# A change to a kernel

A Trainium2 kernel in Tile for eight cores. Each change is traced through the code before it is run; then its result is given, and at the end why.

## The inputs

From the reference program:

~~~python
kernel_name = 'mk_seq_preln_d2_jaxref_r8_3d6d4e'
~~~

The reference program's inputs, by name, type and shape, before any split over the cores:

~~~text
L0_attn_x: bfloat16 [1, 2048, 128]
L0_attn_w_qkv: bfloat16 [384, 128]
L0_attn_w_proj: bfloat16 [128, 128]
L0_attn_q_norm_w: bfloat16 [8]
L0_attn_k_norm_w: bfloat16 [8]
L0_ffn_w_freq_real: bfloat16 [128, 128]
L0_ffn_w_freq_imag: bfloat16 [128, 128]
L0_ffn_bias: bfloat16 [128]
L1_attn_Wq: bfloat16 [128, 128]
L1_attn_bq: bfloat16 [128]
L1_attn_Wk: bfloat16 [128, 128]
L1_attn_bk: bfloat16 [128]
L1_attn_Wv: bfloat16 [128, 128]
L1_attn_bv: bfloat16 [128]
L1_attn_Wo: bfloat16 [128, 128]
L1_attn_bo: bfloat16 [128]
L1_attn_stdp: bfloat16 [16]
L1_ffn_Wq: bfloat16 [128, 2560]
L1_ffn_Wkv: bfloat16 [128, 5120]
L1_ffn_Ws: bfloat16 [128, 40]
L1_ffn_Wd: bfloat16 [128, 40]
L1_ffn_Wo: bfloat16 [64, 640]
~~~

## The kernel

This version passes the check below.

~~~python
import numpy as np
import ml_dtypes
import concourse.bass as bass
from concourse import mybir
from concourse.ap import AP
F32 = mybir.dt.float32
BF = mybir.dt.bfloat16
F16 = mybir.dt.float16
ALU = mybir.AluOpType
ACTF = mybir.ActivationFunctionType
AX = mybir.AxisListType
GROUPS = [list(range(8))]
NEG = -30000.0
CORE = ("core_a", "core_b", "hbm")
def input_shard_spec():
    return {
        "L1_ffn_Wq": (None, CORE),
    }
def bc(ap, shape):
    return ap.to_broadcast(list(shape))
def kernel(tc, ins, outs):
    nc = tc.nc
    out = outs[0]
    ins = {k: v[:] for k, v in ins.items()}
    V, S, G, T, SP = nc.vector, nc.scalar, nc.gpsimd, nc.tensor, nc.sync
    PE_ONLY = {mybir.EngineType.PE}
    S.preload_act_table_set("natural_log_exp_and_others")
    x = ins["L0_attn_x"]
    ident_np = np.eye(128, dtype=np.float32)
    maskT_np = np.where(np.arange(128)[:, None] > np.arange(128)[None, :], NEG, 0.0)
    cst_np = np.concatenate([ident_np, maskT_np, maskT_np.T], 1).astype(ml_dtypes.bfloat16)
    t = np.arange(2048, dtype=np.float32)
    fr = (32.0 ** (-np.arange(0, 8, 2, dtype=np.float32) / 8)).astype(np.float32)
    ang = (t[:, None] * fr[None]).astype(np.float32)
    c_, s_ = np.cos(ang), np.sin(ang)
    cs_np = np.concatenate([c_, c_, s_, s_], 1).astype(np.float32).reshape(16, 128, 16).transpose(1, 0, 2).copy()
    n = np.arange(128)
    th = 2 * np.pi * ((n[:, None] * n[None]) % 128) / 128
    blk = np.kron(np.eye(16), np.ones((8, 8)))
    c0_np = np.cos(th)
    c0_np[0, :] = 0.0
    dft_np = np.concatenate([np.cos(th), np.sin(th), blk, ident_np, c0_np, ident_np - 1.0 / 128], 1).astype(np.float32)
    perm_np = np.zeros((48, 112), np.float32)
    for g in range(4):
        for d in range(8):
            perm_np[g * 8 + d, g * 8 + d] = 1.0
            perm_np[g * 8 + d, 32 + g * 8 + d] = 1.0
            perm_np[g * 8 + (d + 4) % 8, 64 + g * 8 + d] = -1.0 if d < 4 else 1.0
    for d in range(16):
        perm_np[32 + d, 96 + d] = 1.0
    perm_np[0:16, 32:96] *= 8.0 ** -0.5
    cst_d = nc.inline_tensor(cst_np, "k_cst")
    cs_d = nc.inline_tensor(cs_np, "k_cs")
    dft_d = nc.inline_tensor(dft_np, "k_dft")
    perm_d = nc.inline_tensor(perm_np, "k_perm")
    sel_np = np.zeros((128, 2), np.float32)
    sel_np[64, 0] = 1.0
    sel_np[65, 1] = 1.0
    sel_d = nc.inline_tensor(sel_np, "k_sel")
    pid = SP.partition_id()
    with tc.sbuf_pool(name="cp", bufs=1) as cp, tc.sbuf_pool(name="wk", bufs=2) as wk:
        xs = cp.tile([128, 16, 128], BF, name="xs")
        xv = x[0].rearrange("(t p) d -> p t d", p=128)
        w3 = cp.tile([48, 128], BF, name="w3")
        cst = cp.tile([128, 384], BF, name="cst")
        perm = cp.tile([48, 112], F32, name="perm")
        cs_sb = cp.tile([128, 16, 16], F32, name="cs_sb")
        wcol = cp.tile([48, 1], BF, name="wcol")
        sel = cp.tile([128, 2], F32, name="sel")
        wq3 = ins["L0_attn_w_qkv"].rearrange("(s r) d -> s r d", s=3)
        qn_, kn_ = ins["L0_attn_q_norm_w"], ins["L0_attn_k_norm_w"]
        S.dma_start(out=xs[:, 0:4, :], in_=xv[:, 0:4, :])
        S.dma_start(out=cst[:], in_=cst_d[:])
        S.dma_start(out=perm[:], in_=perm_d[:])
        for s in range(3):
            SP.dma_start(out=w3[16 * s:16 * s + 16, :], in_=wq3[s, bass.ds(pid * 16, 16), :])
        SP.dma_start(out=wcol[0:16, :], in_=AP(qn_.tensor, 0, [[0, 2], [1, 8], [1, 1]]))
        SP.dma_start(out=wcol[16:32, :], in_=AP(kn_.tensor, 0, [[0, 2], [1, 8], [1, 1]]))
        S.dma_start(out=xs[:, 4:8, :], in_=xv[:, 4:8, :])
        SP.dma_start(out=cs_sb[:], in_=cs_d[:])
        for c in range(2, 4):
            S.dma_start(out=xs[:, 4 * c:4 * c + 4, :], in_=xv[:, 4 * c:4 * c + 4, :])
        SP.dma_start(out=sel[:], in_=sel_d[:])
        dft = cp.tile([128, 768], F32, name="dft")
        SP.dma_start(out=dft[:], in_=dft_d[:])
        sq = {}
        for nm in ["L0_ffn_w_freq_real", "L0_ffn_w_freq_imag", "L0_attn_w_proj", "L1_attn_Wo"]:
            sq[nm] = cp.tile([128, 128], BF, name=nm)
            SP.dma_start(out=sq[nm][:], in_=ins[nm][:, :])
        kvqw = cp.tile([128, 3, 128], BF, name="kvqw")
        for i, nm in enumerate(["L1_attn_Wk", "L1_attn_Wv", "L1_attn_Wq"]):
            SP.dma_start(out=kvqw[:, i, :], in_=ins[nm][:, :])
        bia = cp.tile([128, 5, 128], BF, name="bia")
        for i, nm in enumerate(["L0_ffn_bias", "L1_attn_bk", "L1_attn_bv", "L1_attn_bq", "L1_attn_bo"]):
            SP.dma_start(out=bia[:, i, :], in_=ins[nm].partition_broadcast(128))
        stdb = cp.tile([128, 1], BF, name="stdb")
        std = ins["L1_attn_stdp"]
        SP.dma_start(out=stdb[:], in_=AP(std.tensor, 0, [[1, 16], [0, 8], [1, 1]]))
        xo = cp.tile([128, 2, 128], BF, name="xo")
        SP.dma_start(out=xo[:], in_=x[0][bass.ds(pid * 256, 256), :].rearrange("(p a) d -> p a d", a=2))
        wcf = cp.tile([128, 960], BF, name="wcf")
        SP.dma_start(out=wcf[:, 0:320], in_=ins["L1_ffn_Wkv"][:, bass.ds(pid * 320, 320)])
        SP.dma_start(out=wcf[:, 320:640], in_=ins["L1_ffn_Wq"][:, :])
        SP.dma_start(out=wcf[:, 640:960], in_=ins["L1_ffn_Wkv"][:, bass.ds(pid * 320 + 2560, 320)])
        wgb = cp.tile([128, 80], BF, name="wgb")
        SP.dma_start(out=wgb[:, 0:40], in_=ins["L1_ffn_Wd"][:, :])
        SP.dma_start(out=wgb[:, 40:80], in_=ins["L1_ffn_Ws"][:, :])
        wos = cp.tile([128, 3, 128], BF, name="wos")
        G.memset(wos[:], 0.0)
        wo5 = ins["L1_ffn_Wo"].rearrange("d (e m) -> d e m", e=5)
        SP.dma_start(out=wos[0:64, :, :], in_=wo5[:, 0:5:2, :])
        SP.dma_start(out=wos[64:128, 0:2, :], in_=wo5[:, 1:4:2, :])
        ident = cst[:, 0:128]
        maskT = cst[:, 128:256]
        maskq = cst[:, 256:384]
        blkm = dft[:, 256:384]
        identf = dft[:, 384:512]
        QT = cp.tile([128, 2048], F16, name="QT")
        KT = [cp.tile([128, 2048], F16, name=f"KT{h}") for h in range(2)]
        stg = cp.tile([128, 16, 4, 32], F16, name="stg")
        va = cp.tile([128, 16, 2, 20], BF, name="va")
        mc = [cp.tile([128, 128], F16, name=f"mc{i}") for i in range(3)]
        for tl in (QT, KT[0], KT[1]):
            V.memset(tl[:], 0.0)
        G.memset(va[:], 1.0)
        for i in range(3):
            G.memset(mc[i][:], 0.0)
        ident16 = cp.tile([128, 128], F16, name="ident16")[:]
        V.tensor_copy(ident16, ident)
        epsc = cp.tile([128, 3], F32, name="epsc")
        G.memset(epsc[:, 0:1], 1e-5)
        G.memset(epsc[:, 1:2], 1e-6)
        G.memset(epsc[:, 2:3], 1.0)
        wpT = cp.tile([128, 128], F32, name="wpT")
        woT = cp.tile([128, 128], F32, name="woT")
        kvqT = cp.tile([128, 384], F32, name="kvqT")
        Mf = cp.tile([128, 128], F32, name="Mf")
        wg = cp.tile([128, 80], F32, name="wg")
        wgc = cp.tile([128, 80], F32, name="wgc")
        OT = cp.tile([16, 2048], F32, name="OT")
        with tc.psum_pool(name="psA", bufs=1) as ps, tc.manual_schedule(engines=PE_ONLY):
            def mtile(dtype=F32):
                return ps.tile([128, 1024 if dtype == F32 else 2048], dtype, name="M", tag="M", bufs=2)
            def xtile(dtype=F32):
                return ps.tile([128, 512 if dtype == F32 else 1024], dtype, name="X", tag="X", bufs=2)
            def misc(dtype=F32):
                return ps.tile([128, 512 if dtype == F32 else 1024], dtype, name="Z", tag="Z", bufs=1)
            accb = ps.tile([128, 2, 4, 2, 32], F32, name="accA", tag="acc", bufs=1)
            wm = cp.tile([48, 1], F32, name="wm")
            V.reduce_sum(wm[:], w3[:], axis=AX.X)
            V.tensor_scalar(wm[:], wm[:], 1.0 / 128, None, ALU.mult)
            wc = cp.tile([48, 128], F32, name="wc")
            V.tensor_scalar(wc[:], w3[:], wm[:], None, ALU.subtract)
            wcw = cp.tile([48, 128], F32, name="wcw")
            G.tensor_scalar(wcw[0:32, :], wc[0:32, :], wcol[0:32, :], None, ALU.mult)
            def weights_T():
                pw = misc()
                T.matmul(pw[:, 0:32], wc[:], perm[:, 0:32], start=True, stop=True)
                T.matmul(pw[:, 32:96], wcw[0:32, :], perm[0:32, 32:96], start=True, stop=True)
                T.matmul(pw[:, 96:112], wc[:], perm[:, 96:112], start=True, stop=True)
                V.tensor_copy(wcT[:, 0, :], pw[:, 0:112])
                V.tensor_tensor(wcT[:, 1, :], pw[:, 0:112], wcT[:, 0, :], ALU.subtract)
            wcT = cp.tile([128, 2, 112], F16, name="wcT")
            xT = cp.tile([128, 2048], BF, name="xT")
            ve = cp.tile([128, 16], F32, name="ve")
            rst = cp.tile([128, 16], F32, name="rst")
            def prep_x(c):
                pt = mtile(BF)
                for i in range(4):
                    T.transpose(pt[:, i * 128:(i + 1) * 128], xs[:, 4 * c + i, :], ident)
                S.copy(xT[:, c * 512:(c + 1) * 512], pt[:, 0:512])
                st = wk.tile([128, 4, 6], F32, name="st")
                mv = wk.tile([128, 4, 2], F32, name="mv")
                for i in range(4):
                    V.bn_stats(st[:, i, :], xs[:, 4 * c + i, :])
                    V.bn_aggr(mv[:, i, :], st[:, i, :])
                cv = ve[:, 4 * c:4 * c + 4]
                G.tensor_scalar(cv, mv[:, :, 1], 1e-5, None, ALU.add)
            def prep_z(c):
                cv = ve[:, 4 * c:4 * c + 4]
                z = xtile()
                zv = z[:, 0:448].rearrange("p (t f) -> p t f", t=4)
                for i in range(4):
                    tok = xT[:, (4 * c + i) * 128:(4 * c + i + 1) * 128]
                    for k in range(2):
                        T.matmul(zv[:, i, :], tok, wcT[:, k, :], start=(k == 0), stop=(k == 1))
                sqv = wk.tile([128, 4, 32], F32, name="sqv")
                S.activation(sqv[:], zv[:, :, 0:32], ACTF.Square)
                ss = wk.tile([128, 4, 4], F32, name="ss")
                V.tensor_reduce(ss[:], sqv[:].rearrange("p t (g d) -> p t g d", d=8), AX.X, ALU.add)
                ee = wk.tile([128, 4], F32, name="ee")
                G.tensor_scalar(ee[:], cv, 1e-6, None, ALU.mult)
                uu = wk.tile([128, 5, 4], F32, name="uu")
                V.scalar_tensor_tensor(uu[:, 0:4, :], ss[:], 0.125, bc(ee[:].unsqueeze(2), [128, 4, 4]), ALU.mult, ALU.add)
                G.tensor_copy(uu[:, 4, :], cv)
                S.activation(uu[:], uu[:], ACTF.Ln)
                rr = wk.tile([128, 5, 4], F32, name="rr")
                S.activation(rr[:], uu[:], ACTF.Exp, scale=-0.5)
                m1 = wk.tile([128, 4, 4, 8], F32, name="m1")
                m2 = wk.tile([128, 4, 4, 8], F32, name="m2")
                csl = cs_sb[:, 4 * c:4 * c + 4, :].unsqueeze(2)
                V.tensor_tensor(m1[:], zv[:, :, 32:64].rearrange("p t (g d) -> p t g d", d=8),
                                bc(csl[:, :, :, 0:8], [128, 4, 4, 8]), ALU.mult)
                V.tensor_tensor(m2[:], zv[:, :, 64:96].rearrange("p t (g d) -> p t g d", d=8),
                                bc(csl[:, :, :, 8:16], [128, 4, 4, 8]), ALU.mult)
                V.tensor_tensor(m1[:], m1[:], m2[:], ALU.add)
                qn = wk.tile([128, 4, 4, 8], F32, name="qn")
                V.tensor_tensor(qn[:], m1[:], bc(rr[:, 0:4, :].unsqueeze(3), [128, 4, 4, 8]), ALU.mult)
                sg4 = stg[:, 4 * c:4 * c + 4]
                V.tensor_copy(sg4[:, :, :, 0:8], qn[:])
                V.tensor_tensor(sg4[:, :, :, 24:32], qn[:], sg4[:, :, :, 0:8], ALU.subtract)
                G.tensor_copy(sg4[:, :, 0:2, 16:24], sg4[:, :, 0:2, 0:8])
                V.tensor_copy(sg4[:, :, 2:4, 8:16], sg4[:, :, 2:4, 0:8])
                G.tensor_copy(sg4[:, :, 0:2, 8:16], sg4[:, :, 0:2, 24:32])
                V.tensor_copy(sg4[:, :, 2:4, 16:24], sg4[:, :, 2:4, 24:32])
                vf = wk.tile([128, 4, 2, 8], F32, name="vf")
                V.tensor_tensor(vf[:], zv[:, :, 96:112].rearrange("p t (h d) -> p t h d", h=2),
                                bc(rr[:, 4, :].unsqueeze(2).unsqueeze(3), [128, 4, 2, 8]), ALU.mult)
                G.tensor_copy(va[:, 4 * c:4 * c + 4, :, 0:8], vf[:])
                G.tensor_tensor(va[:, 4 * c:4 * c + 4, :, 9:17], vf[:], va[:, 4 * c:4 * c + 4, :, 0:8], ALU.subtract)
            def prep_t(c):
                pt2 = mtile(F16)
                for i in range(4):
                    T.transpose(pt2[:, i * 128:(i + 1) * 128], stg[:, 4 * c + i].rearrange("p g f -> p (g f)"), ident16)
                cc = slice(c * 512, (c + 1) * 512)
                V.tensor_copy(QT[0:64, cc], pt2[0:64, 0:512])
                S.copy(KT[0][0:32, cc], pt2[64:96, 0:512])
                S.copy(KT[1][32:64, cc], pt2[96:128, 0:512])
            prep_x(0)
            prep_x(1)
            weights_T()
            prep_z(0)
            prep_x(2)
            prep_z(1)
            prep_x(3)
            prep_t(0)
            prep_z(2)
            prep_z(3)
            for h in range(2):
                G.tensor_scalar(KT[h][64:96, :], KT[h][64:96, :], sel[64:96, h:h + 1], None, ALU.add)
            prep_t(1)
            def tr_w(dst, src, scale=None):
                pt = misc(BF if src.dtype == BF else F32)
                T.transpose(pt[:, 0:128], src, ident if src.dtype == BF else identf)
                if scale is None:
                    S.copy(dst, pt[:, 0:128])
                else:
                    S.activation(dst, pt[:, 0:128], ACTF.Copy, scale=scale)
            sg1 = cp.tile([128, 1], F32, name="sg1")
            wr = cp.tile([128, 3, 128], F32, name="wr")
            uv = cp.tile([128, 2, 128], F32, name="uv")
            kvqf = cp.tile([128, 3, 128], F32, name="kvqf")
            kvqm = cp.tile([128, 3], F32, name="kvqm")
            Cc, Sc, C0 = dft[:, 0:128], dft[:, 128:256], dft[:, 512:640]
            def side0():
                G.tensor_copy(wr[:, 0, :], sq["L0_ffn_w_freq_real"][:])
                G.tensor_copy(wr[:, 1, :], sq["L0_ffn_w_freq_imag"][:])
                G.tensor_scalar(wr[:, 2, :], wr[:, 0, :], -1.0, None, ALU.mult)
                G.tensor_copy(wg[:], wgb[:])
                G.tensor_copy(sg1[:], stdb[:])
                S.activation(sg1[:], sg1[:], ACTF.Exp, scale=-1.0)
                G.tensor_scalar(sg1[:], sg1[:], 1.0, None, ALU.add)
                V.reciprocal(sg1[:], sg1[:])
                V.tensor_reduce(kvqm[:], kvqw[:], AX.X, ALU.add)
                G.tensor_scalar(kvqm[:], kvqm[:], 1.0 / 128, None, ALU.mult)
                G.tensor_tensor(kvqf[:], kvqw[:], bc(kvqm[:].unsqueeze(2), [128, 3, 128]), ALU.subtract)
                tr_w(wpT[:], sq["L0_attn_w_proj"][:])
            def side1():
                pu = misc()
                T.matmul(pu[:, 0:128], wr[:, 0, :], C0, start=True, stop=False)
                T.matmul(pu[:, 0:128], wr[:, 1, :], Sc, start=False, stop=True)
                T.matmul(pu[:, 128:256], wr[:, 1, :], C0, start=True, stop=False)
                T.matmul(pu[:, 128:256], wr[:, 2, :], Sc, start=False, stop=True)
                S.copy(uv[:, 0, :], pu[:, 0:128])
                S.activation(uv[:, 1, :], pu[:, 128:256], ACTF.Copy, scale=-1.0)
            def side2():
                pm = misc()
                T.matmul(pm[:, 0:128], uv[:, 0, :], Cc, start=True, stop=False)
                T.matmul(pm[:, 0:128], uv[:, 1, :], Sc, start=False, stop=True)
                S.activation(Mf[:], pm[:, 0:128], ACTF.Copy, scale=1.0 / 128)
            def side3():
                pg = misc()
                T.matmul(pg[:, 0:80], dft[:, 640:768], wg[:], start=True, stop=True)
                S.copy(wgc[:], pg[:, 0:80])
            sides = [side0, side1, side2, side3,
                     lambda: tr_w(kvqT[:, 0:128], kvqf[:, 0, :]),
                     lambda: tr_w(kvqT[:, 128:256], kvqf[:, 1, :]),
                     lambda: tr_w(kvqT[:, 256:384], kvqf[:, 2, :]),
                     lambda: tr_w(woT[:], sq["L1_attn_Wo"][:], sg1[:])]
            order = [0, 1, 2, 3, 4, 5, 6, 7] + list(range(15, 7, -1))
            def max_units(i, qt):
                nk = (qt + 1) * 128
                m = mc[i % 3]
                units = []
                qsl = QT[:, qt * 128:(qt + 1) * 128]
                two = nk > 1024
                mx = wk.tile([128, 2, 2], F32, name="mx") if two else None
                def scores(o, h, k0, k1):
                    for kk in range(k0, k1, 512):
                        ke = min(kk + 512, k1)
                        T.matmul(o[:, kk - k0:ke - k0], qsl, KT[h][:, kk:ke], start=True, stop=True)
                        if ke == nk:
                            T.matmul(o[:, ke - 128 - k0:ke - k0], ident, maskq, start=False, stop=True, skip_group_check=True)
                def both(k0, k1, dst, neg):
                    def f():
                        p = mtile()
                        for h in range(2):
                            scores(p[:, h * 512:(h + 1) * 512], h, k0, k1)
                        V.tensor_reduce(dst, p[:].rearrange("p (h k) -> p h k", h=2)[:, :, 0:k1 - k0], AX.X, ALU.max, negate=neg)
                    return (f, 2 * (k1 - k0) * 1.04e-3 + 0.07)
                def one(h, k0, k1, dst, neg):
                    def f():
                        p = mtile()
                        scores(p, h, k0, k1)
                        V.tensor_reduce(dst, p[:, 0:k1 - k0], AX.X, ALU.max, negate=neg)
                    return (f, (k1 - k0) * 1.04e-3 + 0.07)
                if nk <= 512:
                    units.append(both(0, nk, m[:, 64:66], True))
                elif nk <= 1024:
                    for h in range(2):
                        units.append(one(h, 0, nk, m[:, 64 + h:65 + h], True))
                else:
                    for h in range(2):
                        units.append(one(h, 0, 1024, mx[:, h, 0:1], False))
                    if nk <= 1536:
                        units.append(both(1024, nk, mx[:, :, 1], False))
                    else:
                        for h in range(2):
                            units.append(one(h, 1024, nk, mx[:, h, 1:2], False))
                def fin():
                    if two:
                        V.tensor_reduce(m[:, 64:66], mx[:], AX.X, ALU.max, negate=True)
                    pt = misc(F16)
                    T.transpose(pt[:, 0:128], m[:], ident16)
                    S.copy(QT[64:66, qt * 128:(qt + 1) * 128], pt[64:66, 0:128])
                return units, fin
            def exp_units(i, qt):
                g, a = i // 4, i % 4
                blocks = [(h, j) for j in range(qt + 1) for h in range(2)]
                groups = [blocks[k:k + 4] for k in range(0, len(blocks), 4)]
                units = []
                for gi, grp in enumerate(groups):
                    st = {}
                    def f1(grp=grp, st=st):
                        p = xtile()
                        for b, (h, j) in enumerate(grp):
                            o = p[:, b * 128:(b + 1) * 128]
                            T.matmul(o, KT[h][:, j * 128:(j + 1) * 128], QT[:, qt * 128:(qt + 1) * 128], start=True, stop=True)
                            if j == qt:
                                T.matmul(o, ident, maskT, start=False, stop=True, skip_group_check=True)
                        st["P"] = wk.tile([128, 512], F16, name="P", bufs=6)
                        W = 128 * len(grp)
                        S.activation(st["P"][:, 0:W], p[:, 0:W], ACTF.Exp)
                    def f2(grp=grp, st=st, gi=gi):
                        for b, (h, j) in enumerate(grp):
                            T.matmul(accb[:, g % 2, a, h, 0:17], st["P"][:, b * 128:(b + 1) * 128], va[:, j, h, 0:17],
                                     start=(gi == 0 and b == 0), stop=True, skip_group_check=True)
                    units.append((f1, f2, 128 * len(grp) * 0.833e-3 + 0.051))
                return units
            def norm_group(g):
                av = accb[:, g % 2]
                ao = wk.tile([128, 4, 2, 17], F32, name="ao")
                S.copy(ao[:], av[:, :, :, 0:17])
                rec = wk.tile([128, 4, 2, 1], F32, name="rec")
                V.reciprocal(rec[:], ao[:, :, :, 8:9])
                O = wk.tile([128, 4, 2, 8], F32, name="O")
                eng = V if g == 3 else G
                eng.tensor_tensor(O[:], ao[:, :, :, 0:8], ao[:, :, :, 9:17], ALU.add)
                eng.tensor_tensor(O[:], O[:], bc(rec[:], [128, 4, 2, 8]), ALU.mult)
                def fin():
                    pt = misc()
                    for a in range(4):
                        T.transpose(pt[0:16, a * 128:(a + 1) * 128], O[:, a].rearrange("p h d -> p (h d)"), identf)
                    tiles = order[4 * g:4 * g + 4]
                    if tiles[0] < tiles[1]:
                        S.copy(OT[:, tiles[0] * 128:tiles[0] * 128 + 512], pt[0:16, 0:512])
                    else:
                        lo = tiles[3]
                        S.copy(OT[:, lo * 128:lo * 128 + 512].rearrange("p (a f) -> p a f", a=4),
                               pt[0:16, 0:512].rearrange("p (a f) -> p a f", a=4)[:, ::-1, :])
                return fin
            sM = tM = 0.0
            sE = tE = 0.0
            mi = ei = nside = 0
            mcur, ecur, pend, events = [], [], [], []
            ready = {}
            def do_f2(keep):
                while len(pend) > keep:
                    pi, f2, lastflag = pend.pop(0)
                    f2()
                    if lastflag and pi % 4 == 3:
                        f = norm_group(pi // 4)
                        events.append((tE + 1.5, f, None))
            def run_events(now):
                for ev in sorted([e for e in events if e[0] <= now], key=lambda e: e[0]):
                    events.remove(ev)
                    ev[1]()
                    if ev[2] is not None:
                        ready[ev[2]] = max(now, ev[0]) + 0.6
            while ei < 16 or ecur or mcur or mi < 16:
                if not mcur and mi < 16:
                    if mi == 3:
                        prep_t(2)
                    if mi == 5:
                        prep_t(3)
                    units, fin = max_units(mi, order[mi])
                    mcur = [(u, c, None) for (u, c) in units]
                    mcur[-1] = (mcur[-1][0], mcur[-1][1], (mi, fin))
                    mi += 1
                if not ecur and ei < 16 and ei in ready:
                    eu = exp_units(ei, order[ei])
                    ecur = [(f1, f2, c, ei, k == len(eu) - 1) for k, (f1, f2, c) in enumerate(eu)]
                    sE = max(sE, ready[ei])
                    tE = max(tE, sE)
                    ei += 1
                if mcur and (not ecur or sM <= sE):
                    u, c, f = mcur.pop(0)
                    u()
                    sM = tM
                    tM += c
                    run_events(sM)
                    if f is not None:
                        events.append((tM + 0.35, f[1], f[0]))
                elif ecur:
                    f1, f2, c, pi, lastflag = ecur.pop(0)
                    f1()
                    sE = tE
                    tE += c
                    pend.append((pi, f2, lastflag))
                    do_f2(2)
                    run_events(sE)
                else:
                    run_events(1e9)
                if sides and tM > 8.0 + 1.5 * nside:
                    sides.pop(0)()
                    nside += 1
            do_f2(0)
            while sides:
                sides.pop(0)()
            run_events(1e9)
        with tc.psum_pool(name="psR", bufs=1) as ps:
            def atile(dtype=F32):
                return ps.tile([128, 512 if dtype == F32 else 1024], dtype, name="A", tag="A", bufs=4)
            OTall = cp.tile([128, 256], F32, name="OTall")
            with tc.collective(replica_groups=GROUPS, shared_outs=[OTall[:]], sems=1) as cc:
                nn = cc.remote_dma_broadcast_einops(OTall[:], OT[:], remote_sem=cc.sems[0], rearrange="R p (S f) -> S (R p) f")
                cc.wait_inc(cc.sems[0], nn, acquire=[OTall[:]])
            def stats(src):
                st = wk.tile([128, 2, 6], F32, name="lst")
                mv = wk.tile([128, 2, 2], F32, name="lmv")
                rs = wk.tile([128, 2], F32, name="lrs", bufs=4)
                for a in range(2):
                    V.bn_stats(st[:, a, :], src[:, a, :])
                    V.bn_aggr(mv[:, a, :], st[:, a, :])
                S.activation(rs[:], mv[:, :, 1], ACTF.Ln, bias=epsc[:, 0:1])
                S.activation(rs[:], rs[:], ACTF.Exp, scale=-0.5)
                return mv, rs
            def rowsT(src, nm, dst=None):
                pt = atile()
                for a in range(2):
                    T.transpose(pt[:, a * 128:(a + 1) * 128], src[:, a, :], identf)
                xT_ = cp.tile([128, 256], F32, name=nm)
                S.copy(xT_[:], pt[:, 0:256])
                return xT_
            pa = atile()
            pav = pa[:, 0:256].rearrange("p (a d) -> p a d", a=2)
            for a in range(2):
                T.matmul(pav[:, a, :], OTall[:, a::2], wpT[:], start=True, stop=True)
            x1 = cp.tile([128, 2, 128], F32, name="x1")
            V.tensor_tensor(x1[:], pav, xo[:], ALU.add)
            x1T = rowsT(x1, "x1T")
            _, r1 = stats(x1)
            x1b = cp.tile([128, 2, 128], F32, name="x1b")
            G.tensor_tensor(x1b[:], x1[:], bc(bia[:, 0:1, :], [128, 2, 128]), ALU.add)
            pa = atile()
            x2 = cp.tile([128, 2, 128], F32, name="x2")
            for a in range(2):
                T.matmul(pa[:, a * 128:(a + 1) * 128], x1T[:, a * 128:(a + 1) * 128], Mf[:], start=True, stop=True)
            for a in range(2):
                V.scalar_tensor_tensor(x2[:, a, :], pa[:, a * 128:(a + 1) * 128], r1[:, a:a + 1], x1b[:, a, :], ALU.mult, ALU.add)
            x2T = rowsT(x2, "x2T")
            _, r2 = stats(x2)
            x2b = cp.tile([128, 2, 128], F32, name="x2b")
            G.tensor_tensor(x2b[:], x2[:], bc(bia[:, 4:5, :], [128, 2, 128]), ALU.add)
            pkv = atile()
            for a in range(2):
                T.matmul(pkv[:, a * 256:(a + 1) * 256], x2T[:, a * 128:(a + 1) * 128], kvqT[:, 0:256], start=True, stop=True)
            pq = atile()
            for a in range(2):
                T.matmul(pq[:, a * 128:(a + 1) * 128], x2T[:, a * 128:(a + 1) * 128], kvqT[:, 256:384], start=True, stop=True)
            kvu = cp.tile([128, 2, 257], F32, name="kvu")
            G.memset(kvu[:, :, 256:257], 1.0)
            for a in range(2):
                V.scalar_tensor_tensor(kvu[:, a, 0:256], pkv[:, a * 256:(a + 1) * 256], r2[:, a:a + 1],
                                       bia[:, 1:3, :].rearrange("p i d -> p (i d)"), ALU.mult, ALU.add)
            ke = cp.tile([128, 2, 128], F32, name="ke")
            S.activation(ke[:], kvu[:, :, 0:128], ACTF.Exp)
            kr = cp.tile([128, 2, 128], F32, name="kr")
            V.tensor_scalar(kr[:], kvu[:, :, 0:128], 0.0, None, ALU.max)
            kk = cp.tile([128, 2, 128], F32, name="kk")
            V.scalar_tensor_tensor(kk[:], ke[:], 1.0, kr[:], ALU.min, ALU.add)
            pkk = atile()
            for a in range(2):
                T.matmul(pkk[:, 0:129], kk[:, a, :], kvu[:, a, 128:257], start=(a == 0), stop=(a == 1))
            kvm = cp.tile([128, 128], F32, name="kvm")
            V.tensor_tensor(kvm[:], pkk[:, 0:128], blkm, ALU.mult)
            kvs = cp.tile([128, 9], F32, name="kvs")
            S.copy(kvs[:, 8:9], pkk[:, 128:129])
            V.tensor_reduce(kvs[:, 0:8], kvm[:].rearrange("p (h v) -> p v h", v=8), AX.X, ALU.add)
            kvr = cp.tile([128, 8, 9], F32, name="kvr")
            with tc.collective(replica_groups=GROUPS, shared_outs=[kvr[:]], sems=1) as cc:
                nn = cc.remote_dma_broadcast_einops(kvr[:], kvs[:], remote_sem=cc.sems[0], repeat="R p f -> S p R f")
                cc.wait_inc(cc.sems[0], nn, acquire=[kvr[:]])
            qu = cp.tile([128, 2, 128], F32, name="qu")
            for a in range(2):
                V.scalar_tensor_tensor(qu[:, a, :], pq[:, a * 128:(a + 1) * 128], r2[:, a:a + 1], bia[:, 3, :], ALU.mult, ALU.add)
            qe = cp.tile([128, 2, 128], F32, name="qe")
            S.activation(qe[:], qu[:], ACTF.Exp)
            qr = cp.tile([128, 2, 128], F32, name="qr")
            V.tensor_scalar(qr[:], qu[:], 0.0, None, ALU.max)
            q2r = cp.tile([128, 2, 128], F32, name="q2r")
            V.scalar_tensor_tensor(q2r[:], qe[:], 1.0, qr[:], ALU.min, ALU.add)
            q2 = rowsT(q2r, "q2T")
            kva = cp.tile([128, 9], F32, name="kva")
            V.tensor_reduce(kva[:], kvr[:].rearrange("p r f -> p f r"), AX.X, ALU.add)
            kvb = cp.tile([128, 2, 128], F32, name="kvb")
            V.tensor_scalar(kvb[:, 1, :], blkm, kva[:, 8:9], None, ALU.mult)
            V.tensor_tensor(kvb[:, 0, :].rearrange("p (h v) -> p h v", v=8), blkm.rearrange("p (h v) -> p h v", v=8),
                            bc(kva[:, 0:8].unsqueeze(1), [128, 16, 8]), ALU.mult)
            pd = atile()
            T.matmul(pd[:, 0:256], kvb[:, 1, :], q2[:], start=True, stop=True)
            pn = atile()
            T.matmul(pn[:, 0:256], kvb[:, 0, :], q2[:], start=True, stop=True)
            dd = cp.tile([128, 256], F32, name="dd")
            S.activation(dd[:], pd[:, 0:256], ACTF.Ln, bias=epsc[:, 1:2])
            S.activation(dd[:], dd[:], ACTF.Exp, scale=-1.0)
            aT = cp.tile([128, 256], F32, name="aT")
            V.tensor_tensor(aT[:], pn[:, 0:256], dd[:], ALU.mult)
            pa = atile()
            for a in range(2):
                T.matmul(pa[:, a * 128:(a + 1) * 128], aT[:, a * 128:(a + 1) * 128], woT[:], start=True, stop=True)
            x3 = cp.tile([128, 2, 128], F32, name="x3")
            V.tensor_tensor(x3[:], pa[:, 0:256].rearrange("p (a d) -> p a d", a=2), x2b[:], ALU.add)
            x3T = rowsT(x3, "x3T")
            mv3, r3 = stats(x3)
            xh = cp.tile([128, 2, 128], BF, name="xh")
            for a in range(2):
                V.tensor_scalar(xh[:, a, :], x3[:, a, :], mv3[:, a, 0:1], r3[:, a:a + 1], ALU.subtract, ALU.mult)
            pt = atile(BF)
            for a in range(2):
                T.transpose(pt[:, a * 128:(a + 1) * 128], xh[:, a, :], ident)
            h3b = cp.tile([128, 256], BF, name="h3b")
            V.tensor_copy(h3b[:], pt[:, 0:256])
            XT = cp.tile([128, 8, 256], BF, name="XT")
            with tc.collective(replica_groups=GROUPS, shared_outs=[XT[:]], sems=1) as cc:
                nn = cc.remote_dma_broadcast_einops(XT[:], h3b[:], remote_sem=cc.sems[0], repeat="R p f -> S p R f")
                cc.wait_inc(cc.sems[0], nn, acquire=[XT[:]])
            XTf = XT[:].rearrange("p r f -> p (r f)")
            pl = atile()
            sg = cp.tile([128, 32, 5], F32, name="sg")
            sgf = sg[:].rearrange("p g e -> p (g e)")
            nr3 = cp.tile([128, 2], F32, name="nr3")
            V.tensor_scalar(nr3[:], r3[:], -1.0, None, ALU.mult)
            for a in range(2):
                T.matmul(pl[:, a * 80:(a + 1) * 80], x3T[:, a * 128:(a + 1) * 128], wgc[:], start=True, stop=True)
            for a in range(2):
                S.activation(sgf[:, a * 80:(a + 1) * 80], pl[:, a * 80:(a + 1) * 80], ACTF.Exp, scale=nr3[:, a:a + 1])
            S.activation(sgf, sgf, ACTF.Ln, bias=epsc[:, 2:3])
            S.activation(sgf, sgf, ACTF.Exp, scale=-1.0)
            win = cp.tile([128, 32, 5], F32, name="win")
            for e in range(5):
                G.memset(win[:, :, e:e + 1], float(e))
            for d in range(1, 5):
                cmp_ = wk.tile([128, 32, 4], F32, name="cmp")
                cv = cmp_[:, :, 0:5 - d]
                V.tensor_tensor(cv, sg[:, :, 0:5 - d], sg[:, :, d:5], ALU.is_ge)
                V.tensor_tensor(win[:, :, 0:5 - d], win[:, :, 0:5 - d], cv, ALU.add)
                V.tensor_tensor(win[:, :, d:5], win[:, :, d:5], cv, ALU.subtract)
            gs = cp.tile([128, 8, 2, 15], F32, name="gs")
            md = cp.tile([128, 2, 8, 5], BF, name="md")
            for a in range(2):
                for w, slots in ((0, (5,)), (1, (0, 10))):
                    g0 = a * 16 + w * 8
                    for so in slots:
                        V.scalar_tensor_tensor(gs[:, :, a, so:so + 5], win[:, g0:g0 + 8, :], 2.0, sg[:, g0:g0 + 8, :], ALU.is_ge, ALU.mult)
                G.tensor_scalar(md[:, a], win[:, a * 16:a * 16 + 8, :], 2.0, None, ALU.is_ge)
            GT = cp.tile([128, 8, 30], F32, name="GT")
            with tc.collective(replica_groups=GROUPS, shared_outs=[GT[:]], sems=1) as cc:
                nn = cc.remote_dma_broadcast_einops(GT[:], gs[:].rearrange("p s a g -> p (s a g)"), remote_sem=cc.sems[0], rearrange="R p (S f) -> S p R f")
                cc.wait_inc(cc.sems[0], nn, acquire=[GT[:]])
            gt = GT[:].rearrange("p r (a g) -> p (r a) g", a=2)
        KQ = cp.tile([128, 16, 2, 128], BF, name="KQ")
        G.memset(KQ[64:128].rearrange("p t a f -> p (t a f)"), 0.0)
        W3 = cp.tile([128, 16, 194], BF, name="W3")
        G.memset(W3[:, :, 192:194], 1.0)
        xfin = out[0].rearrange("(r p a) d -> p r a d", r=8, a=2)
        with tc.psum_pool(name="psD", bufs=1) as ps, tc.manual_schedule(engines=PE_ONLY):
            def misc(dtype=F32):
                return ps.tile([128, 512 if dtype == F32 else 1024], dtype, name="Z", tag="Z", bufs=1)
            def prep1(n, tt):
                G5 = wk.tile([128, 15, 64], BF, name="G5", bufs=3)
                for half, ns in ((0, 8), (1, 7)):
                    p = ps.tile([128, 512], F32, name="PJ", tag="PJ", bufs=2)
                    T.matmul(p[:, 0:ns * 64], XTf[:, tt * 128:(tt + 1) * 128], wcf[:, half * 512:half * 512 + ns * 64], start=True, stop=True)
                    V.tensor_tensor(G5[:, 8 * half:8 * half + ns, :], p[:, 0:ns * 64].rearrange("p (s d) -> p s d", d=64),
                                    bc(gt[:, tt, 8 * half:8 * half + ns].unsqueeze(2), [128, ns, 64]), ALU.mult)
                g3 = G5[:].rearrange("p (g e) d -> p g e d", g=3)
                t1 = wk.tile([128, 3, 2, 64], BF, name="t1", bufs=3)
                V.tensor_tensor(t1[:], g3[:, :, 0:2, :], g3[:, :, 2:4, :], ALU.add)
                t2 = wk.tile([128, 3, 64], BF, name="t2", bufs=3)
                G.tensor_tensor(t2[:], t1[:, :, 0, :], t1[:, :, 1, :], ALU.add)
                G.tensor_tensor(W3[:, tt, 0:192].rearrange("p (g d) -> p g d", g=3), t2[:], g3[:, :, 4, :], ALU.add)
            def prep2(n, tt):
                o = misc(BF)
                T.transpose(o[:, 0:128], W3[:, tt, 0:128], ident)
                S.copy(KQ[0:64, tt, 0, :], o[0:64, 0:128])
                S.copy(KQ[0:64, tt, 1, :], o[64:128, 0:128])
            accs = {}
            cnt = {}
            def e1(qc, j, st):
                hf, qq = qc // 2, qc % 2
                p = ps.tile([128, 512], F32, name="X", tag="X", bufs=3)
                tq = 8 * qq + hf
                T.matmul(p[:].rearrange("p (a f) -> p a f", a=4), KQ[:, j, 0, :], KQ[:, tq:tq + 7:2, 1, :], start=True, stop=True)
                st["P"] = wk.tile([128, 512], BF, name="PD", bufs=5)
                S.activation(st["P"][:], p[:], ACTF.Exp, scale=0.125)
            oS = [cp.tile([128, 8, 64], BF, name=f"oS{i}") for i in range(2)]
            def e2(qc, j, st):
                hf, qq = qc // 2, qc % 2
                if qc not in accs:
                    accs[qc] = ps.tile([128, 4, 66], F32, name="acc", tag="acc", bufs=2)
                    cnt[qc] = 0
                for a in range(4):
                    T.matmul(accs[qc][:, a, 0:65], st["P"][:, a * 128:(a + 1) * 128], W3[:, j, 128:193],
                             start=(cnt[qc] == 0 and a == 0), stop=True, skip_group_check=True)
                cnt[qc] += 1
                if cnt[qc] == 16:
                    rec = wk.tile([128, 4, 1], F32, name="recd")
                    V.reciprocal(rec[:], accs[qc][:, :, 64:65])
                    V.tensor_tensor(oS[hf][:, 4 * qq:4 * qq + 4, :], accs[qc][:, :, 0:64], bc(rec[:], [128, 4, 64]), ALU.mult)
                    if qq == 1:
                        return lambda: owner(hf)
            def owner(hf):
                OR = cp.tile([128, 8, 64], BF, name=f"OR{hf}")
                with tc.collective(replica_groups=GROUPS, shared_outs=[OR[:]], sems=1) as cc:
                    nn = cc.remote_dma_broadcast_einops(OR[:], oS[hf][:].rearrange("p s d -> p (s d)"), remote_sem=cc.sems[0], rearrange="R p (S f) -> S p R f")
                    cc.wait_inc(cc.sems[0], nn, acquire=[OR[:]])
                om = cp.tile([128, 8, 6, 64], BF, name=f"om{hf}")
                G.memset(om[:, :, 5, :], 0.0)
                for h in range(8):
                    eng = G if h in (6, 7) else V
                    eng.tensor_tensor(om[:, h, 0:5, :], bc(OR[:, h:h + 1, :], [128, 5, 64]), bc(md[:, hf, h, :].unsqueeze(2), [128, 5, 64]), ALU.mult)
                def fin1():
                    pt = misc()
                    for b in range(3):
                        for k, h in enumerate((0, 1, 2, 6, 3, 4, 7, 5)):
                            T.matmul(pt[:, b * 128:(b + 1) * 128], om[:, h, 2 * b:2 * b + 2, :].rearrange("p e d -> p (e d)"), ident, start=(k == 0), stop=(k == 7))
                    omT = cp.tile([128, 3, 128], BF, name=f"omT{hf}")
                    V.tensor_copy(omT[:].rearrange("p b t -> p (b t)"), pt[:, 0:384])
                    def fin2():
                        py = misc()
                        for b in range(3):
                            T.matmul(py[:, 0:128], omT[:, b, :], wos[:, b, :], start=(b == 0), stop=(b == 2))
                        xf = cp.tile([128, 128], BF, name=f"xf{hf}")
                        V.tensor_tensor(xf[:], py[:, 0:128], x3[:, hf, :], ALU.add)
                        XF = cp.tile([128, 8, 128], BF, name=f"XF{hf}")
                        with tc.collective(replica_groups=GROUPS, shared_outs=[XF[:]], sems=1) as cc:
                            nn = cc.remote_dma_broadcast_einops(XF[:], xf[:], remote_sem=cc.sems[0], repeat="R p f -> S p R f")
                            cc.wait_inc(cc.sems[0], nn, acquire=[XF[:]])
                        SP.dma_start(out=xfin[:, :, hf, :], in_=XF[:])
                    return fin2
                return fin1
            tiles = [2 * r for r in range(8)] + [2 * r + 1 for r in range(8)]
            done = []
            queue = []
            pend = []
            later = []
            clock = [0.0]
            def emit_e():
                qc, j = queue.pop(0)
                st = {}
                e1(qc, j, st)
                clock[0] += 0.48
                pend.append((qc, j, st))
                drain(2)
                while later and later[0][0] <= clock[0]:
                    f = later.pop(0)[1]()
                    if f is not None:
                        later.append((clock[0] + 4.0, f))
            def drain(keep):
                while len(pend) > keep:
                    f = e2(*pend.pop(0))
                    if f is not None:
                        later.append((clock[0] + 1.0, f))
            prep1(0, tiles[0])
            prep1(1, tiles[1])
            for n, tt in enumerate(tiles):
                prep2(n, tt)
                if n + 2 < 16:
                    prep1(n + 2, tiles[n + 2])
                done.append(tt)
                if n == 3:
                    queue += [(0, j) for j in done]
                elif n == 7:
                    queue += [(0, tt)] + [(1, j) for j in done]
                elif n > 7:
                    queue += [(0, tt), (1, tt)]
                elif n > 3:
                    queue += [(0, tt)]
                for _ in range(2 if n < 8 else 3):
                    if len(queue) > 1:
                        emit_e()
            queue += [(2, j) for j in tiles] + [(3, j) for j in tiles]
            while queue:
                emit_e()
            drain(0)
            while later:
                f = later.pop(0)[1]()
                if f is not None:
                    later.append((0, f))
~~~

## The check

Each version is built for the chip and then run in the instruction-level simulator with its race detector on. The run must end, and the outputs must be finite and agree with the reference within bounds. A version can fail by a data race, a semaphore race, a deadlock, NaN or inf, wrong values, a read of memory that it has not written, or a refusal by the build. The simulator fills memory that was never written with NaN and refuses most reads of bytes that still belong to an earlier tile. Tile gives a tile its slot at its first write; tiles of one tag take their slots in the order in which the code first writes them, while other ready work may be reordered; a deadlock over slots is found when the kernel is built.

## Change 1, to the kernel above

~~~diff
--- before.py
+++ after.py
@@ -57,10 +57,11 @@
     sel_np[64, 0] = 1.0
     sel_np[65, 1] = 1.0
     sel_d = nc.inline_tensor(sel_np, "k_sel")
-    pid = SP.partition_id()
     with tc.sbuf_pool(name="cp", bufs=1) as cp, tc.sbuf_pool(name="wk", bufs=2) as wk:
         xs = cp.tile([128, 16, 128], BF, name="xs")
         xv = x[0].rearrange("(t p) d -> p t d", p=128)
+        SP.dma_start(out=xs[:, 0:4, :], in_=xv[:, 0:4, :])
+        pid = SP.partition_id()
         w3 = cp.tile([48, 128], BF, name="w3")
         cst = cp.tile([128, 384], BF, name="cst")
         perm = cp.tile([48, 112], F32, name="perm")
@@ -69,7 +70,6 @@
         sel = cp.tile([128, 2], F32, name="sel")
         wq3 = ins["L0_attn_w_qkv"].rearrange("(s r) d -> s r d", s=3)
         qn_, kn_ = ins["L0_attn_q_norm_w"], ins["L0_attn_k_norm_w"]
-        S.dma_start(out=xs[:, 0:4, :], in_=xv[:, 0:4, :])
         S.dma_start(out=cst[:], in_=cst_d[:])
         S.dma_start(out=perm[:], in_=perm_d[:])
         for s in range(3):
@@ -138,21 +138,28 @@
         wg = cp.tile([128, 80], F32, name="wg")
         wgc = cp.tile([128, 80], F32, name="wgc")
         OT = cp.tile([16, 2048], F32, name="OT")
-        with tc.psum_pool(name="psA", bufs=1) as ps, tc.manual_schedule(engines=PE_ONLY):
+        with tc.psum_pool(name="psA", bufs=1) as ps:
             def mtile(dtype=F32):
                 return ps.tile([128, 1024 if dtype == F32 else 2048], dtype, name="M", tag="M", bufs=2)
             def xtile(dtype=F32):
                 return ps.tile([128, 512 if dtype == F32 else 1024], dtype, name="X", tag="X", bufs=2)
             def misc(dtype=F32):
                 return ps.tile([128, 512 if dtype == F32 else 1024], dtype, name="Z", tag="Z", bufs=1)
-            accb = ps.tile([128, 2, 4, 2, 32], F32, name="accA", tag="acc", bufs=1)
+            accs_a = {}
+            zer = cp.tile([128, 272], BF, name="zer")
+            G.memset(zer[:], 0.0)
+            def acc_of(g):
+                if g not in accs_a:
+                    accs_a[g] = ps.tile([128, 4, 2, 17], F32, name="accA", tag="acc", bufs=1)
+                    T.matmul(accs_a[g][:].rearrange("p a h d -> p (a h d)"), zer[:, 0:128], zer[:], start=True, stop=True)
+                return accs_a[g]
             wm = cp.tile([48, 1], F32, name="wm")
             V.reduce_sum(wm[:], w3[:], axis=AX.X)
             V.tensor_scalar(wm[:], wm[:], 1.0 / 128, None, ALU.mult)
             wc = cp.tile([48, 128], F32, name="wc")
             V.tensor_scalar(wc[:], w3[:], wm[:], None, ALU.subtract)
             wcw = cp.tile([48, 128], F32, name="wcw")
-            G.tensor_scalar(wcw[0:32, :], wc[0:32, :], wcol[0:32, :], None, ALU.mult)
+            V.tensor_scalar(wcw[0:32, :], wc[0:32, :], wcol[0:32, :], None, ALU.mult)
             def weights_T():
                 pw = misc()
                 T.matmul(pw[:, 0:32], wc[:], perm[:, 0:32], start=True, stop=True)
@@ -237,7 +244,7 @@
             prep_z(2)
             prep_z(3)
             for h in range(2):
-                G.tensor_scalar(KT[h][64:96, :], KT[h][64:96, :], sel[64:96, h:h + 1], None, ALU.add)
+                V.tensor_scalar(KT[h][64:96, :], KT[h][64:96, :], sel[64:96, h:h + 1], None, ALU.add)
             prep_t(1)
             def tr_w(dst, src, scale=None):
                 pt = misc(BF if src.dtype == BF else F32)
@@ -353,12 +360,12 @@
                         S.activation(st["P"][:, 0:W], p[:, 0:W], ACTF.Exp)
                     def f2(grp=grp, st=st, gi=gi):
                         for b, (h, j) in enumerate(grp):
-                            T.matmul(accb[:, g % 2, a, h, 0:17], st["P"][:, b * 128:(b + 1) * 128], va[:, j, h, 0:17],
-                                     start=(gi == 0 and b == 0), stop=True, skip_group_check=True)
+                            T.matmul(acc_of(g)[:, a, h, :], st["P"][:, b * 128:(b + 1) * 128], va[:, j, h, 0:17],
+                                     start=False, stop=True, skip_group_check=True)
                     units.append((f1, f2, 128 * len(grp) * 0.833e-3 + 0.051))
                 return units
             def norm_group(g):
-                av = accb[:, g % 2]
+                av = accs_a[g]
                 ao = wk.tile([128, 4, 2, 17], F32, name="ao")
                 S.copy(ao[:], av[:, :, :, 0:17])
                 rec = wk.tile([128, 4, 2, 1], F32, name="rec")
@@ -590,7 +597,7 @@
                 cc.wait_inc(cc.sems[0], nn, acquire=[GT[:]])
             gt = GT[:].rearrange("p r (a g) -> p (r a) g", a=2)
         KQ = cp.tile([128, 16, 2, 128], BF, name="KQ")
-        G.memset(KQ[64:128].rearrange("p t a f -> p (t a f)"), 0.0)
+        V.memset(KQ[64:128].rearrange("p t a f -> p (t a f)"), 0.0)
         W3 = cp.tile([128, 16, 194], BF, name="W3")
         G.memset(W3[:, :, 192:194], 1.0)
         xfin = out[0].rearrange("(r p a) d -> p r a d", r=8, a=2)
~~~

### Trace

1. The hunks, in order.
 - `pid = SP.partition_id()` moves below the first load of `xs[:, 0:4, :]`, and that load moves from the S queue to the SP queue.
 - The `psA` pool loses `tc.manual_schedule(engines=PE_ONLY)`, so TensorE order there is now chosen by the scheduler.
 - `accb` (one tile, `[128, 2, 4, 2, 32]`) becomes one tile per group, `[128, 4, 2, 17]`, tag `acc`, `bufs=1`. It is first written by a zero matmul from the new `zer` (`[128, 272]` BF).
 - `wcw` and the `KT` selector add move from G to V.
 - `f2` accumulates with `start=False` into `acc_of(g)`, and `norm_group` reads `accs_a[g]`.
 - The memset of `KQ[64:128]` moves from G to V.

2. Moved load and `pid`. `xs` and `xv` are both defined above the new `SP.dma_start(out=xs[:, 0:4, :]...)`. The first use of `pid` is `wq3[s, bass.ds(pid * 16, 16), :]`, later on the same engine, and the name is bound by then. `prep_x(0)` reads `xs[:, 0..3]`; the dependency follows the tile access, whichever queue issued the load. The old S load is removed, so these bytes are still written once.

3. PSUM space in `psA`. M is 1024 × 4 = 4096 bytes, 2 slots, 4 banks. X is 2 banks and Z is 1 bank. `acc` was 2·4·2·32·4 = 2048 bytes; it is now 4·2·17·4 = 544 bytes, padded to one bank. The total is 8 banks, as before. In SBUF `zer` adds 544 bytes per partition, a small growth.

4. Shapes of the zero matmul. The stationary operand `zer[:, 0:128]` is 128×128 and the moving operand is 128×272. The output `p (a h d)` has 4·2·17 = 272 fp32 columns on 128 partitions, under the 512-column limit. `G.memset(zer[:], 0.0)` precedes it in the code and covers all of `zer`, so the product is exact zero and no NaN is read.

5. Accumulation bits. In the Trainium skill (PSUM page) a `first_mm` matmul clears the bits of the whole 2 KiB bank in the quadrants written, then sets those it writes. A later matmul without the flag adds where the bit is set. The zero matmul sets all 272 columns in all four quadrants. Every `f2` matmul then has `start=False` and hits one 17-column slice `[:, a, h, :]`, so it adds. The bank is the sole `acc` slot and nothing else in it uses `start=True`. First trip: g=0, a=0, qt=0, blocks (0,0) and (1,0) add onto zero. Last: g=3, a=3, order[15]=8, 18 blocks in 5 groups, all adding. Their order among themselves is immaterial to the sum beyond rounding.

6. Could an `f2` run ahead of the zero matmul once PE order is free? `acc_of(g)` emits the zero matmul before the first `f2` matmul of g, and its output overlaps every slice. The write-after-write edge on the tile holds each one behind it.

7. Slot turnover with `bufs=1`: can group 1 wait for ever? `do_f2` pops `pend` in order. At the last unit with `pi % 4 == 3` it calls `norm_group(pi // 4)` before any later `f2`. So the code order is zero(0), all `f2` of 0, `S.copy(ao[:], ...)`, zero(1). The release of tile 0 depends only on instructions earlier than zero(1). The names match: `accs_a[g]` exists when `norm_group(g)` runs, and tile 0 is not read after that copy, since `fin` uses `O`.

8. A cycle across tags? P has 6 slots and `do_f2(2)` keeps at most two units pending, so each new P is written after the `f2` of much older ones. M, X, Z and `acc` are each first written in code order. Every release there depends on earlier code, so the code order itself is a feasible schedule and no cycle arises.

9. Free PE order elsewhere in `psA`. Consider `prep_z`: for each i, k=0 has `start=True` and k=1 adds, four i in one bank. `wcT[:, 1, :]` is written after `wcT[:, 0, :]`. If the scheduler put i=1, k=0 before i=0, k=1, the bank-wide clear would turn the i=0 add into an overwrite, giving wrong values on a chip. The same question applies to `f1`, where `maskT` is added to block (0, qt) and block (1, qt) follows with `start=True`, and to `pu` in `side1`, which holds two groups.

10. What orders these? Column ranges do not overlap between i=0, k=1 and i=1, k=0, so a byte-overlap edge is absent. Tile, however, tracks PSUM dependencies per bank within a tensor. For two TensorE instructions on one bank the edge is queue order without a semaphore, meaning code order on the queue. Each of these cases is one tile in one bank, so code order holds. Queue order suffices in hardware: the Trainium skill (TensorE page) states that MATMULs start and complete in program order. This closes the suspicion, provided those bank edges really constrain the scheduler. It remains the weakest point.

11. Other `psA` banks. In `scores`, each 512-column chunk is its own bank with a single start. The mask matmul overlaps its own chunk's last 128 columns and so follows it. Transposes into M and Z do not accumulate. In `weights_T` the row spans are 48 and 32, both from partition 0, in one bank; all are complete groups on different columns.

12. Readers and reuse. `mc[i % 3]` is rewritten by V three tiles later; the transpose that reads it is an ordinary tile access, so the WAR edge is kept. `QT[64:66]` is written by `fin` and is read by `exp_units`, which is emitted only after `ready[ei]` is set, hence after that copy in code. The max matmuls read `QT` earlier, while rows 64:66 of that tile are still 0 from the memset. A `scores` matmul of the same qt cannot slip behind `fin`'s write: the write depends on those scores through `m` and also has a WAR edge.

13. Engine moves. `V.tensor_scalar(wcw[0:32, :], wc[0:32, :], wcol[0:32, :], ...)` has a bf16 `[32, 1]` scalar; the Trainium skill (VectorE page) lets that engine read a `[P, 1]` operand at its own dtype. The `KT` add reads and writes partitions 64:96 in place, element for element, with an fp32 scalar on the same quadrant. It follows `V.memset(tl[:], 0.0)` on those rows. The memset of `KQ[64:128]` is SBUF on V, and `prep2` writes only `KQ[0:64]`; the readers in `e1` wait on both by tile access. All three are legal.

14. Weighing. No certain fault was found. The riskiest new access is the `prep_z` and `f1` interleave of `start=True` and `start=False` groups in one bank with PE order free. The per-bank queue-order edge closes it. The accumulator is closed by the zero matmul with `start=True` over all 272 columns. The forecast is a pass.

Verdict before the run: it passes the check (chance of passing: 77 in 100).

### Result

The version was refused by the build.

~~~text
AssertionError: matmul output free dimension mismatch: expected 272 (rhs free dimension), but got 136
~~~

## Trying a fix

The message concerns a matmul whose moving operand has 272 free elements while its output has 136. The only such call is the zero matmul in `acc_of`. Its output is the tile `[128, 4, 2, 17]` flattened by `"p a h d -> p (a h d)"`, so 4 × 2 × 17 = 136 columns per partition. Its moving operand is `zer[:]`, declared `[128, 272]`. The added line `zer = cp.tile([128, 272], BF, name="zer")` is the fault: it is twice too wide. A repair has to supply 136 moving columns and keep at least 128 for the stationary slice `zer[:, 0:128]`. Declaring `zer` with 136 columns does both, and its memset and the matmul follow the declaration. The `f2` matmuls match already: 17 columns from `va[:, j, h, 0:17]` into a 17-column slice.

~~~diff
--- before.py
+++ after.py
@@ -147,5 +147,5 @@
                 return ps.tile([128, 512 if dtype == F32 else 1024], dtype, name="Z", tag="Z", bufs=1)
             accs_a = {}
-            zer = cp.tile([128, 272], BF, name="zer")
+            zer = cp.tile([128, 136], BF, name="zer")
             G.memset(zer[:], 0.0)
             def acc_of(g):
~~~

Both sides of the zero matmul now have 136 columns, and all 136 accumulator columns are zeroed with their bits set before any `start=False` matmul. `zer` shrinks from 544 to 272 bytes per partition, and PSUM stays at 8 banks. The remaining risk is what the refusal hid: TensorE order in `psA` is free, so `start=True` groups sharing a bank rely on the bank edges, and slots must turn over. A pass is likely. Chance of passing: 82 in 100.

The patched version passed the check.

The run confirms the cause: with 136 columns in `zer` the build accepts the version and the whole check passes, though the patched version was not run on a chip. The patch cures the fault and gives up nothing of the change. Slicing the moving operand in the matmul of `acc_of` to 136 columns would be another place to mend. No hunk of the change was tested alone, so none is proven by itself.

## Why change 1 failed

Outside FP8 DoubleRow, a matmul yields one output column for each column of its moving operand, so both free sizes have to agree in elements. The TensorE page of the Trainium skill describes it as N columns of the moving operand fed in and N result columns out. Before the change no zero matmul existed: `accb` was opened by the `f2` matmuls with `start=True`, whose moving operand and output slice had 17 columns each.

On a chip. The build refuses this version, so no program exists and nothing reaches a chip.

The trace in hindsight. Step 4 went wrong: it says "The output `p (a h d)` has 4·2·17 = 272 fp32 columns". Multiplying in order, 4·2 = 8 and 8·17 = 136, would have shown the mismatch with `zer[:]` on the spot. Step 3 had the right size beside it: 544 bytes in fp32 is 136 elements.

Step 5 repeats the error in "The zero matmul sets all 272 columns", and step 14 rests its closing line on "all 272 columns". Their reasoning on the accumulation bits holds for 136 columns, as the patched version has it.

Step 3 also gives `zer` 544 bytes, which is right for 272 elements of BF at 2 bytes each. The accumulator has 544 bytes as well, in fp32; equal bytes do not mean equal columns.

The TensorE order of steps 9 and 10 is the same in the patched version, which passed the check.

To carry over. When a change adds a matmul or alters an operand or output of one, multiply out the output's free shape and compare it, in elements rather than bytes, with the free size of the moving operand.
